# A change to a kernel

A Trainium2 kernel in raw Bass. Each change is traced through the code before it is run; then its result is given, and at the end why.

## The inputs

The reference program's inputs, by name, type and shape:

~~~text
x: float32 [10000, 512]
src: int32 [2500]
dst: int32 [2500]
L0_gnn_W: float32 [512, 512]
L0_gnn_b: float32 [512]
L0_mix_W_in: float32 [512, 512]
L0_mix_b_in: float32 [512]
L0_mix_Wq: float32 [64, 32]
L0_mix_Wk: float32 [64, 32]
L0_mix_Wv: float32 [64, 64]
L0_mix_W_out: float32 [512, 512]
L0_mix_b_out: float32 [512]
L0_ffn_Wg: float32 [512, 8]
L0_ffn_W1: float32 [8, 512, 32]
L0_ffn_b1: float32 [8, 32]
L0_ffn_W2: float32 [8, 32, 512]
L0_ffn_b2: float32 [8, 512]
L0_ffn_ln_g: float32 [512]
L0_ffn_ln_b: float32 [512]
L0_ffn_out_g: float32 [512]
L0_ffn_out_b: float32 [512]
~~~

## The kernel

This version passes the check below. Parts that the changes do not touch are left out, as marked.

~~~python
from contextlib import ExitStack
import concourse.bass as bass
from concourse import mybir
ALU = mybir.AluOpType
ACT = mybir.ActivationFunctionType
AX = mybir.AxisListType
F32 = mybir.dt.float32
F16 = mybir.dt.float16
I32 = mybir.dt.int32
U32 = mybir.dt.uint32
ROP = bass.bass_isa.ReduceOp
P = 128
N, D = 10000, 512
EDGES = 2500
# ... lines 15 to 17 left out
HC = EXPERTS * HID
# ... lines 19 to 23 left out
ETILES = -(-EDGES // P)
ETAIL = EDGES - (ETILES - 1) * P
EPS = 1e-5
ACT_SCALE = 1024.0
# ... lines 28 to 32 left out
class Tile:
    def __init__(self, base, unroll=1, j=None):
        self.base, self.unroll, self.j = base, unroll, j
        self.n = base if j is None else j * unroll + base
    def slot(self, ring):
        return self.base % ring
    def uses(self, ring):
        if self.j is None:
            return self.base // ring
        return self.j * (self.unroll // ring) + self.base // ring
    def rows(self):
        return TAIL if self.j is None and self.base == TILES - 1 else P
def over_tiles(eng, unroll, stages):
    ahead, behind = max(o for o, _ in stages), min(o for o, _ in stages)
    start = unroll * -(-(unroll - behind) // unroll)
    count = (TILES - 1 - ahead - start) // unroll
    def peeled(lo, hi):
        for s in range(lo, hi):
            for o, body in stages:
                if 0 <= s + o < TILES:
                    body(Tile(s + o))
    peeled(-ahead, start)
    with eng.Fori(0, count) as j:
        for c in range(unroll):
            for o, body in stages:
                body(Tile(start + c + o, unroll, j))
    peeled(start + count * unroll, TILES - behind)
def stand_alone(eng):
    eng.nop(nofuse=True)
class Mem:
    def __init__(self, nc, stack, lasting):
        self.nc, self.stack, self.lasting, self.own = nc, stack, lasting, []
    def sb(self, name, shape, dt=F32):
        return self.stack.enter_context(self.nc.sbuf_tensor(name, shape, dt))
    def ps(self, name, shape, dt=F32):
        return self.stack.enter_context(self.nc.psum_tensor(name, shape, dt))
    def sem(self, name):
        handle = self.lasting.enter_context(self.nc.semaphore(name))
        self.own.append(handle)
        return handle
# ... lines 73 to 78 left out
    def sb(self, name, shape, dt=F32):
        count = 1
        for n in shape[1:]:
            count *= n
        words = -(-count * (2 if dt == F16 else 4) // 4)
        view = self.flat[0:shape[0], self.at:self.at + words]
        self.at += words
        if dt != F32:
            view = view.bitcast(dt)
        if len(shape) == 3:
            view = view.rearrange("p (a b) -> p a b", a=shape[1])
        if len(shape) == 4:
            view = view.rearrange("p (a b c) -> p a b c", a=shape[1], b=shape[2])
        return view
class Chain:
    def __init__(self, eng, sem):
        self.eng, self.sem, self.n = eng, sem, 0
    def do(self, ins):
        self.n += 1
        return ins.then_inc(self.sem, 1)
    def settle(self):
        self.eng.wait_ge(self.sem, self.n)
def load_target_row(sp, j, dst, row, row_in, reused, row_used, last):
    if reused:
        sp.wait_ge(row_used, j)
    cols = ETAIL if last else P
    sp.dma_start(row[:, 0:cols], dst.rearrange("(a e) -> a e", a=1)[:, bass.ds(j * P, cols)]
                 .to_broadcast([P, cols])).then_inc(row_in, 16)
def power_of_two(nc, out, value):
    return nc.vector.tensor_scalar(out.bitcast(I32), value.bitcast(I32), EXP_MASK, None, ALU.bitwise_and)
def prepare(nc, keep, f, src, dst, W_gnn, W_in, b_in, Wq, Wk, dinv_table, y_table):
    with ExitStack() as st:
# ... lines 111 to 140 left out
        ps_d = m.ps("pp_d", [P, D])
        ps_i = m.ps("pp_i", [P, D])
# ... lines 143 to 153 stand in the diff
            @block.gpsimd
# ... lines 155 to 161 stand in the diff
                nc.gpsimd.memset(zero[:], 0.0).then_inc(filled, 1)
                own.do(nc.gpsimd.memset(keep.mhalf[:], -0.5))
                own.do(nc.gpsimd.memset(f.ident16[:], 0.0))
                own.settle()
# ... lines 166 to 174 stand in the diff
                nc.gpsimd.iota(spare_i[:], [[1, 1]], base=N, channel_multiplier=1).then_inc(iota_ok, 1)
                pool.wait_ge(codes_ok, 1)
                stand_alone(pool)
                for j in range(ETILES):
                    nc.gpsimd.tensor_scalar(hot_hi[:, j, :], iota[:, 0:TILES], partf[:, 1, j:j + 1], None,
                                            ALU.is_equal).then_inc(hot_ok, 1)
                pool.wait_ge(peaks_ok, 3)
                nc.gpsimd.partition_all_reduce(peak_all[:], peak[:], P, ROP.max).then_inc(peak_all_ok, 1)
            @block.sync
            def _(sp):
                sp.dma_start(win[:], W_in.rearrange("(k p) n -> p k n", p=P)).then_inc(win_in, 16)
                sp.dma_start(wg[:], W_gnn.rearrange("(k p) n -> p k n", p=P)).then_inc(wg_in, 16)
                sp.wait_ge(filled, 4)
# ... lines 188 to 197 left out
            def _(act):
                act.wait_ge(filled, 4)
# ... lines 200 to 208 left out
                for j in range(PAIRS):
                    act.wait_ge(winT_ps, j + 1)
                    nc.scalar.activation(winT[:, j, :], ps_t[:, j % 2, :], ACT.Copy).then_inc(winT_ok, 1)
                for k in range(KD):
                    act.wait_ge(wqk_ps, k + 1)
                    for qk in range(2):
                        nc.scalar.activation(
                            wqk[:, k, qk * QC:(qk + 1) * QC].rearrange("p (j c) -> p j c", j=PAIRS),
                            ps_w[:, k % 2, :].rearrange("p (j q c) -> p q j c", j=PAIRS, q=2)[:, qk],
                            ACT.Copy).then_inc(wqk_ok, 1)
                act.wait_ge(deg_ok, 1)
                nc.scalar.activation(root[:], deg[:], ACT.Sqrt).then_inc(root_ok, 1)
                act.wait_ge(dinvT_ps, 1)
                nc.scalar.activation(dinvT[:], ps_i[0:TILES, 0:P], ACT.Copy).then_inc(dinvT_ok, 1)
                act.wait_ge(wscale_ok, 1)
                for w, col, c in ((wqk, 0, 0), (wg, D, 1)):
                    for k in range(KD):
                        nc.scalar.activation(keep.w_hi[:, k, col:col + D], w[:, k, :], ACT.Copy,
                                             scale=wscale[:, c:c + 1]).then_inc(w_hi_ok, 1)
            @block.tensor
            def _(pe):
                pe.wait_ge(ident_ok, 1)
# ... lines 231 to 253 left out
                pe.wait_ge(hot_ok, 2 * ETILES)
# ... lines 255 to 258 left out
                pe.wait_ge(dinv_ok, 1)
                nc.tensor.transpose(ps_i[0:TILES, 0:P], keep.dinv[:], keep.ident[:]).then_inc(dinvT_ps, 1)
            @block.vector
            def _(dve):
# ... lines 263 to 267 left out
                nc.vector.tensor_reduce(peak[:, 1:2], wg[:], AX.XY, ALU.max,
                                        apply_absolute_value=True).then_inc(peaks_ok, 1)
                dve.wait_ge(edges_in, 64)
                dve.wait_ge(iota_ok, 2)
# ... lines 272 to 280 left out
                for j in range(ETILES):
                    nc.vector.tensor_scalar(hot_lo[:, j, :], iota[:], partf[:, 0, j:j + 1], None,
                                            ALU.is_equal).then_inc(hot_ok, 1)
# ... lines 284 to 297 left out
                nc.vector.tensor_tensor(peak[:, 0:1], peak[:, 0:1], peakb[:], ALU.max).then_inc(peaks_ok, 1)
                dve.wait_ge(peaks_ok, 2)
                nc.vector.tensor_scalar(peak[:, 1:2], peak[:, 1:2], 1e-30, None, ALU.max).then_inc(peaks_ok, 1)
                dve.wait_ge(deg_ps, 1)
                nc.vector.tensor_scalar(deg[:], ps_d[:, 0:TILES], 1.0, None, ALU.add).then_inc(deg_ok, 1)
                dve.wait_ge(peak_all_ok, 1)
# ... lines 304 to 317 left out
                own.settle()
                nc.vector.tensor_tensor(keep.dinv[:], root[:], error[:], ALU.mult).then_inc(dinv_ok, 1)
                dve.wait_ge(wscale_ok, 1)
                own.do(nc.vector.tensor_scalar(brow_hi[:], brow[:], wscale[0:64, 0:1], None, ALU.mult))
                for n, (w, col, c, k) in enumerate([(w, col, c, k) for w, col, c in ((wqk, 0, 0), (wg, D, 1))
                                                    for k in range(KD)]):
                    dve.wait_ge(w_hi_ok, n + 1)
                    own.do(nc.vector.scalar_tensor_tensor(keep.w_lo[:, k, col:col + D], w[:, k, :],
                                                          wscale[:, c:c + 1], keep.w_hi[:, k, col:col + D],
                                                          ALU.mult, ALU.subtract))
# ... lines 328 to 333 stand in the diff
                own.settle()
    return m.own
def first_pass(nc, keep, f, x, dst, x16_table, h_table, y_table, dinv_table):
    with ExitStack() as st:
# ... lines 338 to 344 stand in the diff
        qb = m.sb("a_q", [P, X, QC])
        bias = keep.g[:, 0, :]
        stats = m.sb("a_stats", [P, R, 6])
# ... lines 348 to 353 stand in the diff
        dinv_rows = m.sb("a_dinv_rows", [P, 1])
        ps_qk = m.ps("ap_qk", [P, R, D])
        ps_h = m.ps("ap_h", [P, R, D])
        ps_q = m.ps("ap_q", [P, R, D])
        x_in = m.sems("a_x_in", X)
        y_out = m.sems("a_y_out", X)
# ... lines 360 to 379 stand in the diff
            return ap.rearrange("p (h s) -> p h s", h=HEADS)
        with nc.Block() as block:
            @block.sync
            def _(sp):
                def load(t):
                    if t.base >= X:
                        sp.wait_ge(y_out[t.slot(X)], 16 * t.uses(X))
                    r = t.rows()
                    sp.dma_start(xb[0:r, t.slot(X), :], x[bass.ds(t.n * P, r), :]).then_inc(x_in[t.slot(X)], 16)
                def store(t):
                    r = t.rows()
                    sp.wait_ge(h_ok, t.n + 1)
                    sp.dma_start(h_table[bass.ds(t.n * P, r), :], hb[0:r, t.slot(R), :]
                                 ).then_inc(h_out[t.slot(R)], 16)
                    sp.wait_ge(y_ok, t.n + 1)
                    sp.dma_start(y_table[bass.ds(t.n * P, r), :], xb[0:r, t.slot(X), :]
                                 ).then_inc(y_out[t.slot(X)], 16)
                def transpose(t):
                    b = t.slot(R)
                    sp.wait_ge(x_lo_ok, t.n + 1)
                    stand_alone(sp)
                    if t.base >= R:
                        sp.wait_ge(qk_ps, t.n + 1 - R)
                    stand_alone(sp)
                    sp.dma_start_transpose(xT[:, b].rearrange("p a (k n) -> p (a k) n", k=KD),
                                           x16[:, b].rearrange("p a n -> p (a n)")).then_inc(xT_in[b], 16)
                def store_halves(t):
                    r, b = t.rows(), t.slot(R)
# ... lines 408 to 418 stand in the diff
                    sp.wait_ge(h_out[q], 16 * len(range(q, TILES, R)))
                    sp.wait_ge(x16_out[q], 16 * len(range(q, TILES, R)))
            @block.gpsimd
            def _(pool):
                def rstd(t):
                    b = t.slot(R)
                    pool.wait_ge(mv_ok, t.n + 1)
                    stand_alone(pool)
# ... lines 427 to 434 stand in the diff
                    nc.gpsimd.tensor_tensor(heads(qb[:, q, :]), heads(qb[:, q, :]),
                                            total[:, t.slot(R), :].unsqueeze(2).to_broadcast([P, HEADS, SLICE]),
                                            ALU.mult).then_inc(q_ok, 1)
                def gather_dinv(t):
                    if t.base % X:
                        return
                    j = t.uses(X)
                    if t.base >= X:
                        pool.wait_ge(dinv_kept, j)
                    stand_alone(pool)
                    nc.gpsimd.tensor_copy(index[:], keep.dst[:, bass.ds(j, 1)]).then_inc(index_ok, 1)
                    pool.wait_ge(index_ok, j + 1)
                    stand_alone(pool)
                    pool.indirect_dma_start(dinv_rows[:], None, dinv_table, bass.IndirectOffsetOnAxis(
                        index[:], 0)).then_inc(dinv_in, 16)
                def keep_dinv(t):
                    if t.base % X != 2:
                        return
                    j = t.uses(X)
# ... lines 454 to 484 stand in the diff
                    dve.wait_ge(qk_ps, t.n + 1)
                    if t.base >= X:
                        dve.wait_ge(q_ps, t.n + 1 - X)
                    nc.vector.tensor_tensor(qb[:, q, :], ps_qk[:, b, 0:QC], bias[:, 0:QC], ALU.add
                                            ).then_inc(q_in_ok, 1)
                def bias_k(t):
                    nc.vector.scalar_tensor_tensor(keep.k[:, t.n, :], ps_qk[:, t.slot(R), QC:2 * QC],
                                                   keep.unscale[:, 0:1], bias[:, QC:2 * QC], ALU.mult, ALU.add
                                                   ).then_inc(k_ok, 1)
                def row_max(t):
# ... lines 495 to 497 left out
                def column_max(t):
                    dve.wait_ge(k_ok, t.n + 1)
                    if t.base == 0 and t.j is None:
                        nc.vector.tensor_copy(keep.kmax[:], keep.k[:, 0, :]).then_inc(kmax_ok, 1)
                    else:
                        dve.wait_ge(kmax_ok, t.n)
                        r = t.rows()
                        nc.vector.tensor_tensor(keep.kmax[0:r], keep.kmax[0:r], keep.k[0:r, t.n, :], ALU.max
                                                ).then_inc(kmax_ok, 1)
                def less_max(t):
                    q = t.slot(X)
                    dve.wait_ge(top_ok, t.n + 1)
                    nc.vector.tensor_tensor(heads(qb[:, q, :]), heads(qb[:, q, :]),
                                            top[:, t.slot(R), :].unsqueeze(2).to_broadcast([P, HEADS, SLICE]),
                                            ALU.subtract).then_inc(less_ok, 1)
                def totals(t):
# ... lines 514 to 516 left out
                    nc.vector.tensor_reduce(total[:, t.slot(R), :], heads(qb[:, t.slot(X), :]), AX.X, ALU.add
                                            ).then_inc(total_ok, 1)
                def reciprocals(t):
                    dve.wait_ge(total_ok, t.n + 1)
                    nc.vector.reciprocal(total[:, t.slot(R), :], total[:, t.slot(R), :]).then_inc(recip_ok, 1)
                def low_q(t):
                    dve.wait_ge(qT_hi_ok, t.n + 1)
# ... lines 524 to 571 stand in the diff
                nc.vector.tensor_copy(bias[:, 0:QC], ps_q[:, 0, 0:QC]).then_inc(bias_ok, 1)
# ... lines 573 to 592 stand in the diff
                    nc.scalar.activation(qb[:, b, :], qb[:, b, :], ACT.Exp, scale=keep.unscale[:, 0:1]
                                         ).then_inc(exp_ok, 1)
                def high_q(t):
                    act.wait_ge(q_ps, t.n + 1)
                    nc.scalar.activation(keep.qT_hi[:, t.n, :], ps_q[:, t.slot(R), 0:QC], ACT.Copy,
                                         scale=ACT_SCALE).then_inc(qT_hi_ok, 1)
                def h_rows(t):
                    b = t.slot(R)
# ... lines 601 to 610 stand in the diff
                def h_product(t):
                    b = t.slot(R)
# ... lines 613 to 618 stand in the diff
                                                    start=(k == 0 and n == 0), stop=(k == KD - 1 and n == 2))
                    last.then_inc(h_ps, 1)
                def qk_product(t):
                    b = t.slot(R)
                    if t.base >= R:
                        pe.wait_ge(q_in_ok, t.n + 1 - R)
                        pe.wait_ge(k_ok, t.n + 1 - R)
# ... lines 626 to 629 left out
                    last.then_inc(qk_ps, 1)
# ... lines 631 to 645 left out
def second_pass(nc, keep, f, dst, x16_table, h_table, y_table, weights):
    with ExitStack() as st:
        m = Mem(nc, st, keep.lasting)
        X, K, R = 8, 4, 2
# ... lines 650 to 652 left out
        xs = m.sb("b_x", [P, X, 2, D], F16)
        ones = m.sb("b_ones", [P, 1], F16)
        kb = m.sb("b_k", [P, K, QC])
        k_hi = m.sb("b_k_hi", [P, K, QC], F16)
# ... lines 657 to 662 stand in the diff
        src_at = m.sb("b_src_at", [P, R], I32)
        dst_at = m.sb("b_dst_at", [P, R], I32)
# ... lines 665 to 669 left out
        (dstrow_in, kT_ps, kcol_ok, kcolB_ok, kmax_ps, kmax_ready, ln_ok, less_ok, exp_ok, k_hi_ok, k_lo_ok, g_ps,
         ones_ok, same_ok, sum_ps, msg_ok, g_ok, rk_ok, src_at_ok, dst_at_ok, filled, g_ready) = (
            m.sem("b_" + n) for n in (
# ... lines 673 to 678 stand in the diff
            return t.uses(K)
        def eslot(t):
            return t.slot(R * K) // K
        with nc.Block() as block:
            @block.sync
            def _(sp):
                def load(t):
                    if t.base >= X:
                        sp.wait_ge(g_ps, t.n + 1 - X)
                    r, q = t.rows(), t.slot(X)
                    sp.dma_start(xs[0:r, q].rearrange("p a n -> p (a n)"), x16_table[bass.ds(t.n * P, r), :]
# ... lines 690 to 695 stand in the diff
                sp.wait_ge(less_ok, f.over_tiles)
                load_fold_inputs(sp, f, *weights)
# ... lines 698 to 703 stand in the diff
                    j, e = etile(t), eslot(t)
                    if t.base >= R * K:
                        pool.wait_ge(sum_ps, j - 1)
                    stand_alone(pool)
                    nc.gpsimd.tensor_copy(src_at[:, e:e + 1], keep.src[:, bass.ds(j, 1)]).then_inc(src_at_ok, 1)
                    pool.wait_ge(src_at_ok, j + 1)
                    stand_alone(pool)
                    pool.indirect_dma_start(hsrc[:, e, :], None, h_table, bass.IndirectOffsetOnAxis(
                        src_at[:, e:e + 1], 0)).then_inc(hsrc_in[e], 16)
                def scatter(t):
                    if not has_edges(t):
                        return
# ... lines 716 to 721 stand in the diff
                    pool.wait_ge(msg_ok, j + 1)
                    if t.base >= K:
                        pool.wait_ge(added, 16 * j)
                    stand_alone(pool)
                    pool.indirect_dma_start(y_table, bass.IndirectOffsetOnAxis(dst_at[:, e:e + 1], 0), msg[:, e, :],
                                            None, compute_op=ALU.add).then_inc(added, 16)
                over_tiles(pool, X, [(3, gather), (-2, scatter)])
                pool.wait_ge(less_ok, f.over_tiles)
                for h in range(2):
                    nc.gpsimd.memset(f.wv[h * HEAD:(h + 1) * HEAD, 1 - h, :], 0.0).then_inc(filled, 1)
                    pool.wait_ge(filled, h + 1)
                nc.gpsimd.memset(f.zbias[:, HC:ZC], 0.0).then_inc(filled, 1)
                pool.wait_ge(filled, 3)
            @block.vector
            def _(dve):
# ... lines 737 to 745 left out
                def less_max(t):
                    if t.base >= K:
                        dve.wait_ge(k_lo_ok, t.n + 1 - K)
# ... lines 749 to 751 left out
                def low_k(t):
                    q = t.slot(K)
                    dve.wait_ge(k_hi_ok, t.n + 1)
                    if t.base >= K:
                        dve.wait_ge(g_ps, t.n + 1 - K)
                    r = t.rows()
                    nc.vector.tensor_tensor(k_lo[0:r, q, :], kb[0:r, q, :], k_hi[0:r, q, :], ALU.subtract
                                            ).then_inc(k_lo_ok, 1)
                def same_target(t):
                    if not has_edges(t):
                        return
                    j = etile(t)
                    dve.wait_ge(dstrow_in, 16 * (j + 1))
                    if t.base >= R * K:
# ... lines 766 to 772 stand in the diff
                nc.vector.reciprocal(keep.rk[:], keep.rk[:]).then_inc(rk_ok, 1)
                dve.wait_ge(rk_ok, 2)
# ... lines 775 to 778 left out
            def _(act):
                act.wait_ge(ln_ok, 1)
                def exponent(t):
                    b = t.slot(K)
                    act.wait_ge(less_ok, t.n + 1)
                    r = t.rows()
                    nc.scalar.activation(kb[0:r, b, :], kb[0:r, b, :], ACT.Exp, bias=ln_act[0:r]).then_inc(exp_ok, 1)
                def high_k(t):
                    q, r = t.slot(K), t.rows()
                    act.wait_ge(exp_ok, t.n + 1)
                    if t.base >= K:
                        act.wait_ge(g_ps, t.n + 1 - K)
                    nc.scalar.activation(k_hi[0:r, q, :], kb[0:r, q, :], ACT.Copy).then_inc(k_hi_ok, 1)
                def message(t):
# ... lines 793 to 798 left out
                    nc.scalar.activation(msg[:, e, :], ps_e[:, e, :], ACT.Identity,
                                         scale=keep.dst_dinv[:, bass.ds(j, 1)]).then_inc(msg_ok, 1)
# ... lines 801 to 807 left out
            def _(pe):
# ... lines 809 to 817 left out
                def products(t):
                    q, r = t.slot(K), t.rows()
                    pe.wait_ge(x_in[t.slot(X)], 16 * (t.uses(X) + 1))
# ... lines 821 to 834 left out
                def sum_edges(t):
# ... lines 836 to 839 left out
                    pe.wait_ge(hsrc_in[e], 16 * (t.uses(R * K) + 1))
# ... lines 841 to 872 left out
        f.over_tiles = -(-m.at // QC)
        f.loaded = m.at
        f.sem = {n: m.sem("f_" + n) for n in ("win_in", "wout_in", "wv_in", "col_in", "row_in", "w1_in", "w2_in",
                                              "b2_in", "b1_in", "out_in")}
def load_fold_inputs(sp, f, W_in, b_in, Wv, W_out, b_out, gnn_b, Wg, W1, b1, W2, b2, ln_g, ln_b, out_g, out_b):
    sem = f.sem
# ... lines 879 to 901 left out
def fold(nc, keep, f, y_table, used_sems):
    with ExitStack() as st:
# ... lines 904 to 917 left out
        scale = m.sb("f_scale", [P, 4])
# ... lines 919 to 931 left out
        sem = dict(f.sem)
# ... lines 933 to 976 left out
                nc.gpsimd.iota(iota_i[:], [[1, EXPERTS]], base=0, channel_multiplier=0).then_inc(sem["iota_ok"], 1)
# ... lines 978 to 980 left out
                pool.wait_ge(sem["peaks_ok"], 5)
                nc.gpsimd.partition_all_reduce(peak_all[:, 1:5], peak[:, 1:5], P, ROP.max
                                               ).then_inc(sem["peak_all_ok"], 1)
# ... lines 984 to 1027 left out
                own = Chain(dve, sem["own"])
# ... lines 1029 to 1040 left out
                dve.wait_ge(sem["iota_ok"], 1)
# ... lines 1042 to 1045 left out
                                        ).then_inc(sem["peaks_ok"], 1)
                nc.vector.tensor_reduce(peak[:, 1:2], w1g[:], AX.XY, ALU.max, apply_absolute_value=True
                                        ).then_inc(sem["peaks_ok"], 1)
                dve.wait_ge(sem["w2_in"], 16)
                nc.vector.tensor_reduce(peak[:, 2:3], f.w2[:], AX.XY, ALU.max, apply_absolute_value=True
                                        ).then_inc(sem["peaks_ok"], 1)
# ... lines 1052 to 1056 left out
                                        ).then_inc(sem["peaks_ok"], 1)
                dve.wait_ge(sem["peaks_ok"], 4)
                nc.vector.tensor_scalar(peak[:, 1:5], peak[:, 1:5], 1e-25, None, ALU.max
                                        ).then_inc(sem["peaks_ok"], 1)
                dve.wait_ge(sem["peak_all_ok"], 1)
# ... lines 1062 to 1148 left out
def third_pass(nc, keep, f, y_table, out):
    with ExitStack() as st:
# ... lines 1151 to 1153 left out
        X, Y, R, H, G = 16, Y_SLOTS, 2, 8, GROUP
        yb, y_in = f.y, f.y_in
        x1 = a.sb("c_x1", [P, X, D])
        hb = a.sb("c_h", [P, H, HC])
# ... lines 1158 to 1192 left out
        ps_h = m.ps("cp_h", [P, D])
# ... lines 1194 to 1201 left out
        sem = {n: m.sem("c_" + n) for n in names}
# ... lines 1203 to 1209 left out
        with nc.Block() as block:
            @block.sync
            def _(sp):
                def load(t):
# ... lines 1214 to 1220 left out
                def store(t):
# ... lines 1222 to 1268 left out
                    pe.wait_ge(sem["h_ok"], t.n + 1)
# ... lines 1270 to 1357 left out
            def _(act):
                def norm1(t):
                    q, g = t.slot(X), t.slot(X) // G
                    act.wait_ge(sem["shift1_ok"], t.uses(G) + 1)
                    nc.scalar.activation(x2[:, q, :], x1[:, q, :], ACT.Identity, bias=shift1[:, q:q + 1],
                                         scale=rs1[:, g, 0, q % G:q % G + 1]).then_inc(sem["x2_ok"], 1)
                def square1(t):
# ... lines 1365 to 1368 left out
                    nc.scalar.activation(square[:, 0], x1[:, q, :], ACT.Square, bias=sum1[:, q:q + 1],
                                         scale=-float(D), accum_out=ssq1[:, q:q + 1]).then_inc(sem["ssq1_ok"], 1)
                def square2(t):
# ... lines 1372 to 1375 left out
                    nc.scalar.activation(square[:, 1], x2[:, q, :], ACT.Square, bias=sum2[:, q:q + 1],
                                         scale=-float(D), accum_out=ssq2[:, q:q + 1]).then_inc(sem["ssq2_ok"], 1)
# ... lines 1378 to 1383 left out
                def gelu(t):
# ... lines 1385 to 1387 left out
                    nc.scalar.activation(hb[:, t.slot(H), :], ps_z[:, 0:HC], ACT.Gelu_apprx_tanh,
                                         scale=f.z_unscale[:]).then_inc(sem["gelu_ok"], 1)
# ... lines 1390 to 1409 left out
            def _(pool):
# ... lines 1411 to 1413 left out
                def rstd1(t):
# ... lines 1415 to 1420 left out
                    nc.gpsimd.tensor_scalar(base1[:, 0, :], of_group(ssq1, t), (1 + EPS) * small / D ** 3,
                                            EPS * EPS * small, ALU.mult, ALU.add).then_inc(sem["base1_ok"], 1)
                    nc.gpsimd.tensor_scalar(base1[:, 1, :], of_group(ssq1, t), 1.0 / D ** 3, EPS,
                                            ALU.mult, ALU.add).then_inc(sem["base1_ok"], 1)
# ... lines 1425 to 1427 left out
                    nc.gpsimd.tensor_tensor(rs1[:, at], base1[:], f.powers[:], ALU.pow).then_inc(sem["rs1_ok"], 1)
# ... lines 1429 to 1473 left out
                def weigh(t):
                    hs = hb[:, t.slot(H), :].rearrange("p (e j) -> p e j", e=EXPERTS)
                    pool.wait_ge(sem["hconf_ok"], t.uses(G) + 1)
                    pool.wait_ge(sem["gelu_ok"], t.n + 1)
                    nc.gpsimd.tensor_tensor(hs, hs, hconf[:, t.slot(X), :].unsqueeze(2).to_broadcast(
                        [P, EXPERTS, HID]), ALU.mult).then_inc(sem["h_ok"], 1)
# ... lines 1480 to 1504 left out
def program(nc, x, src, dst, gnn_W, gnn_b, W_in, b_in, Wq, Wk, Wv, W_out, b_out, Wg, W1, b1, W2, b2, ln_g, ln_b,
# ... lines 1506 to 1510 left out
    keep, f = Namespace(), Namespace()
    with ExitStack() as st:
        keep.lasting = st.enter_context(ExitStack())
        m = Mem(nc, st, keep.lasting)
        keep.ident = m.sb("ident", [P, P])
        keep.mhalf = m.sb("mhalf", [P, 1])
        keep.one = m.sb("one", [P, 1])
        keep.src = m.sb("src_t", [P, ETILES], I32)
        keep.dst = m.sb("dst_t", [P, ETILES], I32)
        keep.dstf = m.sb("dst_f", [P, ETILES])
        keep.dst_dinv = m.sb("dst_dinv", [P, ETILES])
        keep.padding = m.sb("padding", [P, ETILES])
        keep.target = m.sb("target", [P, ETILES], I32)
        keep.dinv = m.sb("dinv", [P, TILES])
        keep.hcoef = m.sb("hcoef", [P, TILES])
        keep.unscale = m.sb("unscale", [P, 2])
        keep.kmax = m.sb("kmax", [P, QC])
        keep.spare = m.sb("spare", [P, 1])
        keep.rk = m.sb("rk", [P, 2])
# ... lines 1530 to 1536 stand in the diff
        f.powers = m.sb("powers", [P, 2, GROUP])
        f.z_half = m.sb("z_half", [P, 1])
# ... lines 1539 to 1541 left out
        keep.k = m.sb("k_logits", [P, TILES, QC])
        fold_buffers(nc, keep, f, keep.lasting)
        with ExitStack() as st2:
            w2 = Mem(nc, st2, keep.lasting)
            keep.w_hi = w2.sb("w_hi", [P, KD, 2 * D], F16)
# ... lines 1547 to 1549 left out
            used_sems = prepare(nc, keep, f, src, dst, gnn_W, W_in, b_in, Wq, Wk, dinv_table, y_table)
            used_sems = used_sems + first_pass(nc, keep, f, x, dst, x16_table, h_table, y_table, dinv_table)
# ... lines 1552 to 1576 left out
~~~

## The check

Each version is built for the chip and then run in the instruction-level simulator with its race detector on. The run must end, and the outputs must be finite and agree with the reference within bounds. A version can fail by a data race, a semaphore race, a deadlock, NaN or inf, wrong values, a read of memory that it has not written, or a refusal by the build. The simulator fills memory that was never written with NaN and refuses most reads of bytes that still belong to an earlier tile.

## Change 1, to the kernel above

~~~diff
--- before.py
+++ after.py
@@ -143,11 +143,11 @@
         (win_in, wg_in, bd_in, bcol_in, edges_in, dinv_out, spare_out) = (
             m.sem("p_" + n) for n in ("win_in", "wg_in", "bd_in", "bcol_in", "edges_in",
                                       "dinv_out", "spare_out"))
-        (filled, ident_ok, earlier_ok, iota_ok, pool_own, peaks_ok, peak_all_ok, deg_ok, dinv_ok, dve_own,
+        (filled, ident_ok, iota_ok, pool_own, peaks_ok, peak_all_ok, deg_ok, dinv_ok, dve_own,
          winT_ps, winT_ok, wqk_ps, wqk_ok, bcolB_ok, brow_ps, hot_ok, deg_ps, dinvT_ps, dinvT_ok,
          codes_ok, wscale_ok, w_hi_ok, root_ok) = (
             m.sem("p_" + n) for n in (
-                "filled", "ident_ok", "earlier_ok", "iota_ok", "pool_own", "peaks_ok", "peak_all_ok", "deg_ok",
+                "filled", "ident_ok", "iota_ok", "pool_own", "peaks_ok", "peak_all_ok", "deg_ok",
                 "dinv_ok", "dve_own", "winT_ps", "winT_ok", "wqk_ps", "wqk_ok", "bcolB_ok", "brow_ps", "hot_ok",
                 "deg_ps", "dinvT_ps", "dinvT_ok", "codes_ok", "wscale_ok", "w_hi_ok", "root_ok"))
         with nc.Block() as block:
@@ -155,7 +155,6 @@
             def _(pool):
                 own = Chain(pool, pool_own)
                 own.do(nc.gpsimd.memset(keep.ident[:], 0.0))
-                own.do(nc.gpsimd.memset(keep.earlier[:], 1.0))
                 nc.gpsimd.memset(bd[:], 0.0).then_inc(filled, 1)
                 nc.gpsimd.memset(keep.src[:], 0).then_inc(filled, 1)
                 nc.gpsimd.memset(keep.dst[:], N).then_inc(filled, 1)
@@ -166,9 +165,6 @@
                 nc.gpsimd.affine_select(out=keep.ident[:], in_=keep.ident[:], compare_op=ALU.not_equal,
                                         fill=1.0, base=0, pattern=[[-1, P]],
                                         channel_multiplier=1).then_inc(ident_ok, 1)
-                nc.gpsimd.affine_select(out=keep.earlier[:], in_=keep.earlier[:], compare_op=ALU.is_gt,
-                                        fill=0.0, base=0, pattern=[[-1, P]], channel_multiplier=1
-                                        ).then_inc(earlier_ok, 1)
                 own.do(nc.gpsimd.affine_select(out=f.ident16[:], in_=f.ident16[:], compare_op=ALU.not_equal,
                                                fill=1.0, base=0, pattern=[[-1, P]], channel_multiplier=1))
                 nc.gpsimd.iota(iota_i[:], [[1, P]], base=0, channel_multiplier=0).then_inc(iota_ok, 1)
@@ -328,6 +324,9 @@
                 own.settle()
                 dve.wait_ge(dinv_ok, 1)
                 own.do(nc.vector.tensor_scalar(keep.hcoef[:], keep.dinv[:], keep.unscale[:, 1:2], None, ALU.mult))
+                dve.wait_ge(dinvT_ps, 1)
+                own.settle()
+                own.do(nc.vector.tensor_tensor(keep.dinv[:], keep.dinv[:], keep.hcoef[:], ALU.mult))
                 own.do(nc.vector.tensor_copy(keep.bias16[0:1, :], brow_hi[0:1, :]))
                 own.do(nc.vector.scalar_tensor_tensor(keep.bias16[32:33, :], brow[32:33, :], wscale[32:33, 0:1],
                                                       brow_hi[32:33, :], ALU.mult, ALU.subtract))
@@ -338,7 +337,7 @@
         m = Mem(nc, st, st)
         X, R = 4, 2
         xb = m.sb("a_x", [P, X, D])
-        xn = m.sb("a_xn", [P, D])
+        xn = (m.sb("a_xn", [P, D]), keep.g[:, 1, :])
         x16 = m.sb("a_x16", [P, R, 2, D], F16)
         xT = m.sb("a_xT", [P, R, 2, D], F16)
         hb = m.sb("a_h", [P, R, D])
@@ -348,6 +347,7 @@
         mv = m.sb("a_mv", [P, R, 2])
         var = m.sb("a_var", [P, R, 1])
         rs = m.sb("a_rs", [P, X])
+        shift = m.sb("a_shift", [P, X])
         top = m.sb("a_top", [P, R, HEADS])
         total = m.sb("a_total", [P, R, HEADS])
         index = m.sb("a_index", [P, 1], I32)
@@ -360,20 +360,14 @@
         h_out = m.sems("a_h_out", R)
         x16_out = m.sems("a_x16_out", R)
         xT_in = m.sems("a_xT_in", R)
-        (stats_ok, mv_ok, var_ok, rstd_ok, xn_ok, x_hi_ok, x_lo_ok, qk_ps, h_ps, k_ok, kmax_ok,
+        (stats_ok, mv_ok, var_ok, rstd_ok, shift_ok, xn_ok, x_hi_ok, x_lo_ok, qk_ps, h_ps, k_ok, kmax_ok,
          q_in_ok, bias_ps, bias_ok, top_ok, less_ok, exp_ok, total_ok, recip_ok, q_ok, q_ps, qT_hi_ok, qT_lo_ok,
          h_ok, y_ok) = (
             m.sem("a_" + n) for n in (
-                "stats_ok", "mv_ok", "var_ok", "rstd_ok", "xn_ok", "x_hi_ok", "x_lo_ok",
+                "stats_ok", "mv_ok", "var_ok", "rstd_ok", "shift_ok", "xn_ok", "x_hi_ok", "x_lo_ok",
                 "qk_ps", "h_ps", "k_ok", "kmax_ok", "q_in_ok", "bias_ps", "bias_ok", "top_ok", "less_ok",
                 "exp_ok", "total_ok", "recip_ok", "q_ok",
                 "q_ps", "qT_hi_ok", "qT_lo_ok", "h_ok", "y_ok"))
-        dstrow = keep.g[:, 1, P:2 * P].bitcast(I32)
-        before = keep.g[:, 1, 2 * P:2 * P + P // 2].bitcast(F16)
-        prev = m.sb("a_prev", [P, 1])
-        move = m.sb("a_move", [P, 1])
-        dstrow_in, before_ok, prev_ok, moved_ok, target_ok = (
-            m.sem("a_" + n) for n in ("dstrow_in", "before_ok", "prev_ok", "moved_ok", "target_ok"))
         index_ok, dinv_kept = m.sem("a_index_ok"), m.sem("a_dinv_kept")
         dinv_in = Mem(nc, st, keep.lasting).sem("a_dinv_in")
         def heads(ap):
@@ -408,11 +402,7 @@
                     sp.wait_ge(x_lo_ok, t.n + 1)
                     sp.dma_start(x16_table[bass.ds(t.n * P, r), :], x16[0:r, b].rearrange("p a n -> p (a n)")
                                  ).then_inc(x16_out[b], 16)
-                def load_targets(t):
-                    if t.base % X == 0:
-                        load_target_row(sp, t.uses(X), dst, dstrow, dstrow_in, t.base >= X, before_ok,
-                                        t.j is None and t.base // X == ETILES - 1)
-                over_tiles(sp, X, [(1, transpose), (1, store_halves), (3, load), (3, load_targets), (0, store)])
+                over_tiles(sp, X, [(1, transpose), (3, load), (2, store_halves), (0, store)])
                 for q in range(X):
                     sp.wait_ge(y_out[q], 16 * len(range(q, TILES, X)))
                 for q in range(R):
@@ -427,8 +417,14 @@
                     nc.gpsimd.tensor_scalar(var[:, b], mv[:, b, 1:2], EPS, ACT_SCALE ** -2, ALU.add, ALU.mult
                                             ).then_inc(var_ok, 1)
                     pool.wait_ge(var_ok, t.n + 1)
-                    nc.gpsimd.tensor_tensor(rs[:, t.slot(X):t.slot(X) + 1], var[:, b], keep.mhalf[:], ALU.pow
-                                            ).then_inc(rstd_ok, 1)
+                    q = t.slot(X)
+                    nc.gpsimd.tensor_tensor(rs[:, q:q + 1], var[:, b], keep.mhalf[:], ALU.pow).then_inc(rstd_ok, 1)
+                    pool.wait_ge(rstd_ok, t.n + 1)
+                    if t.base >= X:
+                        pool.wait_ge(x_hi_ok, t.n + 1 - X)
+                    stand_alone(pool)
+                    nc.gpsimd.tensor_scalar(shift[:, q:q + 1], mv[:, b, 0:1], rs[:, q:q + 1], -1.0, ALU.mult,
+                                            ALU.mult).then_inc(shift_ok, 1)
                 def normalise_q(t):
                     q = t.slot(X)
                     pool.wait_ge(recip_ok, t.n + 1)
@@ -454,31 +450,23 @@
                     pool.wait_ge(dinv_in, 16 * (j + 1))
                     stand_alone(pool)
                     nc.gpsimd.tensor_copy(keep.dst_dinv[:, bass.ds(j, 1)], dinv_rows[:]).then_inc(dinv_kept, 1)
-                over_tiles(pool, X, [(-2, normalise_q), (2, rstd), (0, gather_dinv), (0, keep_dinv)])
+                over_tiles(pool, X, [(-2, normalise_q), (3, rstd), (0, gather_dinv), (0, keep_dinv)])
             @block.vector
             def _(dve):
-                def norm(t):
-                    q = t.slot(X)
-                    dve.wait_ge(rstd_ok, t.n + 1)
-                    if t.base >= 1:
-                        dve.wait_ge(x_hi_ok, t.n)
-                        dve.wait_ge(x_lo_ok, t.n)
-                    nc.vector.tensor_scalar(xn[:], xb[:, q, :], mv[:, t.slot(R), 0:1], rs[:, q:q + 1],
-                                            ALU.subtract, ALU.mult).then_inc(xn_ok, 1)
                 def statistics(t):
                     dve.wait_ge(x_in[t.slot(X)], 16 * (t.uses(X) + 1))
                     nc.vector.bn_stats(stats[:, t.slot(R), :], xb[:, t.slot(X), :]).then_inc(stats_ok, 1)
                 def aggregate(t):
                     dve.wait_ge(stats_ok, t.n + 1)
                     if t.base >= R:
-                        dve.wait_ge(var_ok, t.n + 1 - R)
-                        dve.wait_ge(xn_ok, t.n + 1 - R)
+                        dve.wait_ge(shift_ok, t.n + 1 - R)
                     stand_alone(dve)
                     nc.vector.bn_aggr(mv[:, t.slot(R), :], stats[:, t.slot(R), :]).then_inc(mv_ok, 1)
                 def low_half(t):
+                    dve.wait_ge(xn_ok, t.n + 1)
                     dve.wait_ge(x_hi_ok, t.n + 1)
                     b = t.slot(R)
-                    nc.vector.tensor_tensor(x16[:, b, 1, :], xn[:], x16[:, b, 0, :], ALU.subtract
+                    nc.vector.tensor_tensor(x16[:, b, 1, :], xn[b][:], x16[:, b, 0, :], ALU.subtract
                                             ).then_inc(x_lo_ok, 1)
                 def bias_q(t):
                     b, q = t.slot(R), t.slot(X)
@@ -524,48 +512,9 @@
                     nc.vector.scalar_tensor_tensor(keep.qT_lo[:, t.n, :], ps_q[:, t.slot(R), 0:QC], ACT_SCALE,
                                                    keep.qT_hi[:, t.n, :], ALU.mult, ALU.subtract
                                                    ).then_inc(qT_lo_ok, 1)
-                def find_earlier(t):
-                    if t.base % X:
-                        return
-                    j = t.uses(X)
-                    dve.wait_ge(dstrow_in, 16 * (j + 1))
-                    if t.base >= X:
-                        dve.wait_ge(moved_ok, 3 * j)
-                    nc.vector.scalar_tensor_tensor(before[:], dstrow[:], keep.dstf[:, bass.ds(j, 1)],
-                                                   keep.earlier[:], ALU.is_equal, ALU.mult, accum_out=prev[:]
-                                                   ).then_inc(before_ok, 1)
-                def distance_to_spare(t):
-                    if t.base % X:
-                        return
-                    j = t.uses(X)
-                    dve.wait_ge(before_ok, j + 1)
-                    nc.vector.tensor_scalar(prev[:], prev[:], keep.padding[:, bass.ds(j, 1)], 0.0, ALU.add,
-                                            ALU.is_gt).then_inc(prev_ok, 1)
-                    nc.vector.tensor_scalar(move[:], keep.spare[:], keep.dstf[:, bass.ds(j, 1)], None,
-                                            ALU.subtract).then_inc(moved_ok, 1)
-                def distance_if_before(t):
-                    if t.base % X:
-                        return
-                    j = t.uses(X)
-                    dve.wait_ge(prev_ok, j + 1)
-                    dve.wait_ge(moved_ok, 3 * j + 1)
-                    nc.vector.tensor_tensor(move[:], move[:], prev[:], ALU.mult).then_inc(moved_ok, 1)
-                def target_or_spare(t):
-                    if t.base % X:
-                        return
-                    j = t.uses(X)
-                    dve.wait_ge(moved_ok, 3 * j + 2)
-                    nc.vector.tensor_tensor(move[:], move[:], keep.dstf[:, bass.ds(j, 1)], ALU.add
-                                            ).then_inc(moved_ok, 1)
-                def keep_target(t):
-                    if t.base % X:
-                        return
-                    j = t.uses(X)
-                    dve.wait_ge(moved_ok, 3 * j + 3)
-                    nc.vector.tensor_copy(keep.target[:, bass.ds(j, 1)], move[:]).then_inc(target_ok, 1)
                 def self_loop(t):
-                    dve.wait_ge(h_ok, t.n + 1)
-                    nc.vector.scalar_tensor_tensor(xb[:, t.slot(X), :], hb[:, t.slot(R), :],
+                    dve.wait_ge(h_ps, t.n + 1)
+                    nc.vector.scalar_tensor_tensor(xb[:, t.slot(X), :], ps_h[:, t.slot(R), :],
                                                    keep.dinv[:, bass.ds(t.n, 1)], xb[:, t.slot(X), :],
                                                    ALU.mult, ALU.add).then_inc(y_ok, 1)
                 dve.wait_ge(bias_ps, 1)
@@ -573,20 +522,23 @@
                 nc.vector.tensor_scalar(bias[:, QC:2 * QC], ps_q[:, 0, QC:2 * QC], keep.unscale[:, 0:1], None,
                                         ALU.mult).then_inc(bias_ok, 1)
                 dve.wait_ge(bias_ok, 2)
-                over_tiles(dve, X, [(1, low_half), (-1, bias_q), (-2, totals), (-1, bias_k), (-2, reciprocals),
-                                    (-1, row_max), (2, statistics), (-1, less_max), (2, aggregate),
-                                    (-1, column_max), (0, find_earlier), (0, distance_to_spare),
-                                    (0, distance_if_before), (0, self_loop), (0, target_or_spare), (2, norm),
-                                    (0, keep_target), (-3, low_q)])
+                over_tiles(dve, X, [(-1, bias_q), (-1, bias_k), (-1, row_max), (-1, less_max), (2, low_half),
+                                    (-2, totals), (-2, reciprocals), (0, self_loop), (3, statistics),
+                                    (3, aggregate), (-1, column_max), (-3, low_q)])
             @block.scalar
             def _(act):
-                def high_half(t):
-                    b = t.slot(R)
-                    act.wait_ge(xn_ok, t.n + 1)
+                def halve(t):
+                    b, q = t.slot(R), t.slot(X)
+                    act.wait_ge(shift_ok, t.n + 1)
+                    if t.base >= R:
+                        act.wait_ge(x_lo_ok, t.n + 1 - R)
+                    nc.scalar.activation(xn[b][:], xb[:, q, :], ACT.Identity, bias=shift[:, q:q + 1],
+                                         scale=rs[:, q:q + 1]).then_inc(xn_ok, 1)
                     if t.base >= R:
                         act.wait_ge(xT_in[b], 16 * t.uses(R))
                         act.wait_ge(x16_out[b], 16 * t.uses(R))
-                    nc.scalar.activation(x16[:, b, 0, :], xn[:], ACT.Copy).then_inc(x_hi_ok, 1)
+                    nc.scalar.activation(x16[:, b, 0, :], xb[:, q, :], ACT.Identity, bias=shift[:, q:q + 1],
+                                         scale=rs[:, q:q + 1]).then_inc(x_hi_ok, 1)
                 def exponent(t):
                     b = t.slot(X)
                     act.wait_ge(less_ok, t.n + 1)
@@ -601,10 +553,9 @@
                     act.wait_ge(h_ps, t.n + 1)
                     if t.base >= R:
                         act.wait_ge(h_out[b], 16 * t.uses(R))
-                        act.wait_ge(y_ok, t.n + 1 - R)
                     nc.scalar.activation(hb[:, b, :], ps_h[:, b, :], ACT.Identity,
                                          scale=keep.hcoef[:, bass.ds(t.n, 1)]).then_inc(h_ok, 1)
-                over_tiles(act, X, [(-3, high_q), (0, h_rows), (-1, exponent), (2, high_half)])
+                over_tiles(act, X, [(2, halve), (-1, exponent), (0, h_rows), (-3, high_q)])
             @block.tensor
             def _(pe):
                 parts = ((0, keep.w_hi), (1, keep.w_hi), (0, keep.w_lo))
@@ -613,6 +564,7 @@
                     pe.wait_ge(xT_in[b], 16 * (t.uses(R) + 1))
                     if t.base >= R:
                         pe.wait_ge(h_ok, t.n + 1 - R)
+                        pe.wait_ge(y_ok, t.n + 1 - R)
                     for k in range(KD):
                         for n, (half, ws) in enumerate(parts):
                             last = nc.tensor.matmul(ps_h[:, b, :], xT[:, b, half, k * P:(k + 1) * P], ws[:, k, D:2 * D],
@@ -657,6 +609,10 @@
         k_lo = m.sb("b_k_lo", [P, K, QC], F16)
         ln_act = m.sb("b_ln_act", [P, 1])
         dstrow = m.sb("b_dstrow", [P, P], I32)
+        earlier = m.sb("b_earlier", [P, P])
+        before = m.sb("b_before", [P, P], F16)
+        prev = m.sb("b_prev", [P, 1])
+        move = m.sb("b_move", [P, 1])
         same = m.sb("b_same", [P, R, P])
         hsrc = m.sb("b_hsrc", [P, R, D])
         msg = m.sb("b_msg", [P, R, D])
@@ -673,6 +629,8 @@
                 "dstrow_in", "kT_ps", "kcol_ok", "kcolB_ok", "kmax_ps", "kmax_ready", "ln_ok", "less_ok", "exp_ok",
                 "k_hi_ok", "k_lo_ok", "g_ps", "ones_ok", "same_ok", "sum_ps", "msg_ok",
                 "g_ok", "rk_ok", "src_at_ok", "dst_at_ok", "filled", "g_ready"))
+        earlier_ok, before_ok, prev_ok, moved_ok, target_ok = (
+            m.sem("b_" + n) for n in ("earlier_ok", "before_ok", "prev_ok", "moved_ok", "target_ok"))
         def has_edges(t):
             return t.base % K == 0
         def etile(t):
@@ -690,6 +648,9 @@
                                  ).then_inc(x_in[q], 16)
                 def load_targets(t):
                     if has_edges(t):
+                        if t.base >= K:
+                            sp.wait_ge(before_ok, etile(t))
+                            stand_alone(sp)
                         load_target_row(sp, etile(t), dst, dstrow, dstrow_in, t.base >= K, same_ok,
                                         t.j is None and t.base // K == ETILES - 1)
                 over_tiles(sp, X, [(3, load_targets), (7, load)])
@@ -698,6 +659,11 @@
             @block.gpsimd
             def _(pool):
                 nc.gpsimd.memset(ones[:], 1.0).then_inc(ones_ok, 1)
+                nc.gpsimd.memset(earlier[:], 1.0).then_inc(earlier_ok, 1)
+                pool.wait_ge(earlier_ok, 1)
+                nc.gpsimd.affine_select(out=earlier[:], in_=earlier[:], compare_op=ALU.is_gt,
+                                        fill=0.0, base=0, pattern=[[-1, P]], channel_multiplier=1
+                                        ).then_inc(earlier_ok, 1)
                 def gather(t):
                     if not has_edges(t):
                         return
@@ -716,6 +682,7 @@
                     j, e = etile(t), eslot(t)
                     if t.base >= R * K:
                         pool.wait_ge(added, 16 * (j - 1))
+                    pool.wait_ge(target_ok, j + 1)
                     stand_alone(pool)
                     nc.gpsimd.tensor_copy(dst_at[:, e:e + 1], keep.target[:, bass.ds(j, 1)]).then_inc(dst_at_ok, 1)
                     pool.wait_ge(dst_at_ok, j + 1)
@@ -766,7 +733,48 @@
                         dve.wait_ge(sum_ps, j - 1)
                     nc.vector.tensor_scalar(same[:, eslot(t), :], dstrow[:], keep.dstf[:, bass.ds(j, 1)],
                                             None, ALU.is_equal).then_inc(same_ok, 1)
-                over_tiles(dve, X, [(3, less_max), (1, low_k), (2, same_target)])
+                def find_earlier(t):
+                    if not has_edges(t):
+                        return
+                    j = etile(t)
+                    if t.base >= K:
+                        dve.wait_ge(moved_ok, 3 * j)
+                    nc.vector.scalar_tensor_tensor(before[:], dstrow[:], keep.dstf[:, bass.ds(j, 1)],
+                                                   earlier[:], ALU.is_equal, ALU.mult, accum_out=prev[:]
+                                                   ).then_inc(before_ok, 1)
+                def distance_to_spare(t):
+                    if not has_edges(t):
+                        return
+                    j = etile(t)
+                    dve.wait_ge(before_ok, j + 1)
+                    nc.vector.tensor_scalar(prev[:], prev[:], keep.padding[:, bass.ds(j, 1)], 0.0, ALU.add,
+                                            ALU.is_gt).then_inc(prev_ok, 1)
+                    nc.vector.tensor_scalar(move[:], keep.spare[:], keep.dstf[:, bass.ds(j, 1)], None,
+                                            ALU.subtract).then_inc(moved_ok, 1)
+                def distance_if_before(t):
+                    if not has_edges(t):
+                        return
+                    j = etile(t)
+                    dve.wait_ge(prev_ok, j + 1)
+                    dve.wait_ge(moved_ok, 3 * j + 1)
+                    nc.vector.tensor_tensor(move[:], move[:], prev[:], ALU.mult).then_inc(moved_ok, 1)
+                def target_or_spare(t):
+                    if not has_edges(t):
+                        return
+                    j = etile(t)
+                    dve.wait_ge(moved_ok, 3 * j + 2)
+                    nc.vector.tensor_tensor(move[:], move[:], keep.dstf[:, bass.ds(j, 1)], ALU.add
+                                            ).then_inc(moved_ok, 1)
+                def keep_target(t):
+                    if not has_edges(t):
+                        return
+                    j = etile(t)
+                    dve.wait_ge(moved_ok, 3 * j + 3)
+                    nc.vector.tensor_copy(keep.target[:, bass.ds(j, 1)], move[:]).then_inc(target_ok, 1)
+                dve.wait_ge(earlier_ok, 2)
+                over_tiles(dve, X, [(3, less_max), (1, low_k), (2, same_target), (2, find_earlier),
+                                    (1, distance_to_spare), (1, distance_if_before), (0, target_or_spare),
+                                    (0, keep_target)])
                 dve.wait_ge(g_ps, TILES)
                 nc.vector.tensor_scalar(keep.rk[:], ps_s[:, :, 0], ACT_SCALE, None, ALU.mult).then_inc(rk_ok, 1)
                 dve.wait_ge(rk_ok, 1)
@@ -1530,7 +1538,6 @@
         keep.qT_hi = m.sb("qT_hi", [P, TILES, QC], F16)
         keep.qT_lo = m.sb("qT_lo", [P, TILES, QC], F16)
         keep.g = m.sb("g", [P, 2, D])
-        keep.earlier = keep.g[:, 1, 0:P]
         f.ident16 = m.sb("ident16", [P, P], F16)
         f.iota = m.sb("iota8", [P, EXPERTS])
         f.hscale = m.sb("hscale", [P, 1])
~~~

### Trace

1. The hunks in order.
 - `prepare`: `earlier_ok`, the memset and the mask of `keep.earlier` go. `keep.dinv` is multiplied in place by `keep.hcoef` after `dve.wait_ge(dinvT_ps, 1)`.
 - `first_pass` buffers: `xn` becomes a pair (`a_xn`, `keep.g[:, 1, :]`). `shift` and `shift_ok` are new; the target buffers and semaphores go.
 - Sync: `store_halves` moves to offset 2; `load_targets` goes.
 - Pool: `rstd` moves to offset 3 and also writes `shift`.
 - Vector: `norm` and the five target stages go. `aggregate` waits on `shift_ok`, `low_half` reads `xn[b]`, `self_loop` reads `ps_h`, and the stages are reordered.
 - Scalar: `halve` writes `xn[b]` and the high half; `h_rows` loses its `y_ok` wait.
 - Tensor: `h_product` gains a `y_ok` wait.
 - `second_pass`: the mask, the target stages and five semaphores arrive. `load_targets` waits on `before_ok`, `scatter` on `target_ok`.
 - `program`: `keep.earlier` goes.

2. Does the in-place `keep.dinv` product destroy a value still needed? The printed reader on another engine is `nc.tensor.transpose(ps_i[0:TILES, 0:P], keep.dinv[:], ...)`, whose completion raises `dinvT_ps`. The product waits for 1 on it, and `own.settle()` covers the `hcoef` write. ACT had already waited on `dinvT_ps` before any `w_hi_ok`, which DVE waits for above, so no cycle appears. The value becomes dinv times hcoef, which suits a `self_loop` that reads the raw product.

3. Does `keep.g[:, 1, :]` collide with anything? `bias` is `keep.g[:, 0, :]`; `dstrow` and `before`, the former users of half 1, have left the first pass. Both entries of `xn` are [128, 512] float32, so `xn[b][:]` is well formed. The old `earlier` no longer lives there.

4. The statistics chain, slots R = 2 and X = 4. For tile 4, `aggregate` overwrites `mv[:, 0]` after `shift_ok` reaches 3, so `rstd(2)` has read both columns. `rstd(4)` writes `rs[:, 0]` before its wait on `x_hi_ok` 1. Can `halve(0)` still be reading that scale? `mv_ok` 5 needs `x_in[0]` at 32, hence `load(4)`, which waits `y_out[0]` 16. That store waits `y_ok` 1; `self_loop(0)` waits `h_ps` 1, behind `xT_in[0]`, `x_lo_ok` 1 and `x_hi_ok` 1. The old read is complete. `shift[:, 0]` has its own explicit wait. A value pointer plus an immediate -1.0 on GpSimd reads SBUF only.

5. `halve` for t = 0, 1 skips the reuse waits. For t = 2 it waits `x_lo_ok` 1 before `xn[0]`, then `xT_in[0]` 16 and `x16_out[0]` 16 before the high half. For t = 78, slot 0, the last two are 16 * 39. `low_half` waits `xn_ok` and `x_hi_ok`, so both inputs are ready. The result is x * rs + shift, with shift = -mean * rs, which equals the old (x - mean) * rs. Tile 78 loads 16 rows into `xb` slot 2; the other rows hold tile 74's finite values.

6. Is there a cycle at a middle step s = 20? ACT `halve(22)` needs `shift_ok` 23 from Pool's step 19, `x_lo_ok` 21 from DVE's step 18, `transpose(20)` from SP's step 19 and `store_halves(20)` from step 18. DVE's `bias_q(19)` to `less_max(19)` need `qk_ps` 20. `low_half(22)` follows that `halve`; `totals(18)` needs an exponent issued in ACT step 19. `self_loop(20)` needs `h_ps` 21, and `h_product(20)` needs `xT_in` from SP step 19, `h_ok` 19 and `y_ok` 19. SP's `store_halves(22)` needs `x_lo_ok` 23, before `store(20)`. Nothing printed points backwards. The PE stage list is left out.

7. `h_rows` without `y_ok`: `hb` is now read only by the store to `h_table`, and `h_out[b]` at 16 * uses still guards its slot. `h_product` waits on both `h_ok` and `y_ok` of t - 2 before rewriting `ps_h[:, b]`, so the matmul cannot overtake either reader.

8. How are the two readers of `ps_h[:, b]` ordered against each other? `ps_h` is [P, 2, 512] float32, so each slot is 2 KiB, one bank over four quadrants. ACT executes `act.wait_ge(h_ps, t.n + 1)` and, apart from `h_out`, goes straight to `nc.scalar.activation(hb[:, b, :], ps_h[:, b, :], ...)`. DVE executes `dve.wait_ge(h_ps, t.n + 1)` and goes to `scalar_tensor_tensor(..., ps_h[:, t.slot(R), :], ...)`. Formerly DVE waited on `h_ok` and read `hb`, so one engine alone read the bank. Now for t = 0 both are released by `h_ps` = 1. `h_ok` 1 is not awaited by `self_loop`, and `y_ok` 1 is not awaited by `h_rows`.

9. Could an indirect edge separate them? ACT's preceding `exponent(t-1)` waits `less_ok`, which DVE raises before `self_loop(t)`, not after it. DVE's preceding `totals(t-2)` waits an exponent of ACT's previous step, also earlier than `h_rows(t)`. The next common points, `h_product(t+2)` and `store(t)`, come after both. No edge exists in either direction, for any tile.

10. Are two reads harmless? The Trainium skill's PSUM page says no: two of TensorE, ScalarE and VectorE on one bank and quadrant at once raise a collision, ScalarE read against VectorE read included, with wrong data returned to the readers. Guarding is by bank and quadrant, with no exemption for reads. This is an unordered PSUM bank conflict.

11. Second pass, j = 0, 1 and 19 (tiles 0, 4, 76). `find_earlier` follows `same_target`, which waits `dstrow_in` 16 * (j + 1). The reload waits `before_ok` j and, inside `load_target_row`, `same_ok` j, so both readers are done. `moved_ok` gains three per j: j = 1 waits 3, then 4, 5, 6; j = 19 ends at 60. `earlier` is memset, waited for, masked, and DVE waits for 2. `scatter` waits `target_ok` j + 1 before copying the column. For j = 19 only 68 columns of `dstrow` are new; the row's stale columns matter only to rows from 68 up, which `keep.padding` sends to the spare. DVE's lowest offset becomes 0; its start stays 8 and its loop count stays 8.

12. Growth in the second pass is under 1 KiB per partition, and five semaphores are added; the totals are not printed. Operands there match the old types.

13. The target move, `rs` reuse and `dinv` product are each closed by a line. What stands is step 8, present on every tile with no ordering edge. The remaining doubt is whether the detector counts two reads of one bank as a conflict. The forecast is a PSUM bank conflict between `h_rows` and `self_loop`.

Verdict before the run: it fails with a data race (chance of passing: 36 in 100).

### Result

The version failed with a data race.

~~~text
PsumBankConflict: PSUM bank conflict (core 0): Activation READ(ap_h) and the earlier DVE READ(ap_h) both use PSUM bank 2, partitions 0-31, and nothing orders them: the earlier instruction is DVE instruction #74 and engine Activation is only synchronized with DVE instructions through #72.
Prior Instruction I-952 : DVE TensorScalarPtr wait:S[a_h_ps]>=1 out=[dt.float32@a_x_set:[[2048, 128], [1, 512]]] in=[dt.float32@ap_h_set:[[1024, 128], [1, 512]], dt.float32@dinv_set:[[79, 128], [1, 1]], dt.float32@a_x_set:[[2048, 128], [1, 512]]] op0=AluOpType.mult reverse0=False op1=AluOpType.add reverse1=False apply_transpose=False is_tensor_scalar_addr=False is_scalar_tensor_tensor=True is_tensor_tensor_scan=False negate_second_output=False  update:S[a_y_ok]++1
Current Instruction I-1592 : ACT Activation wait:S[a_h_ps]>=1 out=[dt.float32@a_h_set:[[1024, 128], [1, 512]]] in=[dt.float32@ap_h_set:[[1024, 128], [1, 512]], 0, dt.float32@hcoef_set:[[79, 128], [1, 1]], 0] func=ActivationFunctionType.Identity  update:S[a_h_ok]++1
~~~

## Trying a fix

Step 8 found it: DVE I-952 and Activation I-1592 both wait only on `a_h_ps` 1 and read `ap_h` bank 2, partitions 0-31. One edge is needed; awaiting `h_ok` in `self_loop` restores the original order and already implies `h_ps`.

~~~diff
--- before.py
+++ after.py
@@ -514,5 +514,5 @@
                                                    ).then_inc(qT_lo_ok, 1)
                 def self_loop(t):
-                    dve.wait_ge(h_ps, t.n + 1)
+                    dve.wait_ge(h_ok, t.n + 1)
                     nc.vector.scalar_tensor_tensor(xb[:, t.slot(X), :], ps_h[:, t.slot(R), :],
                                                    keep.dinv[:, bass.ds(t.n, 1)], xb[:, t.slot(X), :],
~~~

`h_ok` at t.n + 1 is raised by the ACT read of the same slot, so the DVE read follows it on every tile; `h_product` still awaits both readers. A cycle is the new risk, but `h_rows(t)` follows `exponent(t-1)`, whose `less_ok` DVE raises before `self_loop(t)`, and `halve(t+2)`, whose `x_lo_ok` comes from an earlier DVE step. No space or semaphore is added. A fault hidden in the second pass remains possible. Chance of passing: 85 in 100.

The patched version passed the check.

The run confirms that the conflict is gone and that the check finds no second fault behind it; the patched version was not run on a chip. The patch cures the fault: `self_loop` still reads `ps_h`, now after the ScalarE read. It gives up the overlap of those two reads, and from tile 2 on `self_loop` again stands behind the `h_out` wait of `h_rows`. `h_product` keeps both waits, of which `y_ok` now implies `h_ok`. No hunk was tested alone.

## Why change 1 failed

The deciding rule stands in the message ("nothing orders them") and in the Trainium skill's PSUM page: ScalarE and VectorE may not access one bank and quadrant at once, reads included. Before the change, `self_loop` read `hb` after `h_ok`, so ScalarE alone read the bank.

A chip would be exposed too: the page measured this read pair raising `PSUM_COLLISION` and returning wrong data when the streams overlapped. This kernel on a chip: not run.

The trace in hindsight. The forecast was right. Step 8 decided it; step 9 ruled out an indirect edge between the two reads, and step 10 answered whether read against read is harmless.

Steps 6 and 9 rest partly on a guess: the wait inside `totals` is in left-out lines. Step 11 relies on `keep.padding`, whose filling is not printed; step 6 says that the PE list is left out.

The result settles step 13's doubt: two reads of one bank do count as a conflict. The patched version keeps the moved target stages, the `rs` reuse and the in-place `keep.dinv` product, and passes to the end with all of them.

To carry over. When a change makes a second engine read a PSUM bank directly instead of an SBUF copy, look for an edge, direct or through other waits, that orders the two readers; sharing the producer's semaphore does not order them, and two engines' unordered reads of one bank and quadrant are a conflict.
